# A change to a kernel

A Trainium2 kernel in raw Bass. Each change is traced through the code before it is run; then its result is given, and at the end why.

## The inputs

From the reference program:

~~~python
kernel_name = 'mk_xattn_ffn_d1_seqx_r4_293de5'
~~~

The reference program's inputs, by name, type and shape:

~~~text
x: float32 [2, 512, 512]
ctx_2048: float32 [2, 1024, 512]
L0_xattn_Wq: float32 [512, 512]
L0_xattn_bq: float32 [512]
L0_xattn_Wkv: float32 [512, 1024]
L0_xattn_bkv: float32 [1024]
L0_xattn_Wp: float32 [512, 512]
L0_xattn_bp: float32 [512]
L0_ffn_Wg: float32 [8, 512, 512]
L0_ffn_Wu: float32 [8, 512, 512]
L0_ffn_Wd: float32 [8, 512, 512]
L0_ffn_Wr: float32 [512, 8]
L0_ffn_temperature: float32 [1]
~~~

## The kernel

This version passes the check below. Parts that the changes do not touch are left out, as marked.

~~~python
import concourse.bass as bass
from concourse import mybir
from contextlib import ExitStack
import numpy as np
F32, F16, BF16 = mybir.dt.float32, mybir.dt.float16, mybir.dt.bfloat16
I16, I32 = mybir.dt.int16, mybir.dt.int32
ALU = mybir.AluOpType
ACT = mybir.ActivationFunctionType
AX = mybir.AxisListType
P = 128
T, S, D = 1024, 2048, 512
H, HD = 16, 32
HQ = 8
E, F = 8, 512
HALF = T // 2
DK = D // P
QT, KT = T // P, S // P
SG = S // 512
WS = 64.0
PS = 2.0 ** 14
SUBNORMAL = 2.0 ** 24
Q_BANKS = (4, 5, 7, 3)
LN255 = float(np.log(255.0))
HALVES = (slice(0, 2), slice(2, 4))
PASSES = ((0, 0), (0, 1), (1, 0))
LN_EPS = 1e-5
RSQRT_GUESS = 0x5F3759DF
GOLDEN_CENTER = float(1.0 / np.e)
GOLDEN_LOWER = float(0.5 - np.log(4.0 / 3.0))
GOLDEN_UPPER = 0.5
class Steps:
    def __init__(self, engine, sem, base=0, passed=None):
        self.engine, self.sem, self.base, self.n, self.passed = engine, sem, base, 0, passed
    def mark(self, instruction):
        self.n += 1
        instruction.then_inc(self.sem, 1)
        return self.n
    def after(self, n):
        self.engine.wait_ge(self.sem, self.base + n)
    def link(self, instruction):
        self.mark(instruction)
        self.engine.wait_ge(self.sem, self.base + self.n)
        if self.passed:
            self.passed()
def before(k, n):
    return max(k - n, 0) if isinstance(k, int) else k - n
def xattn_moe(nc, A_x, A_ctx, A_wq, A_bq, A_wkv, A_bkv, A_wp, A_bp, A_wg, A_wu, A_wd, A_wr, A_temp, out):
    x_t = A_x.rearrange("b (t p) d -> p (b t) d", p=P)
# ... lines 49 to 51 left out
    x1_rows = nc.dram_tensor("x1_rows", (T, 2 * D), F16, kind="Internal").ap()
    w_rows = [w.rearrange("e (c p) n -> e p c n", p=P) for w in (A_wg, A_wu, A_wd)]
    ctx = ExitStack()
    with ctx:
        def sb(name, shape, dt=F32):
            return ctx.enter_context(nc.sbuf_tensor(name, shape, dt))
        def sem(name):
            return ctx.enter_context(nc.semaphore(name))
# ... lines 60 to 62 left out
        spare = sb("spare", [P, 12288])
        work = sb("work", [P, 13824])
        resid = sb("resid", [P, QT, D])
        values_region = sb("values_region", [P, KT * D // 2])
        def view(region, at, words, dt, pattern=None, **dims):
            v = region[:, at:at + words]
            if dt != F32:
                v = v.bitcast(dt)
            return v.rearrange(pattern, **dims) if pattern else v
        key_parts = view(keys_region, 0, H * S // 4, F16, "p (h k) -> p h k", h=H // 2)
        q_int = view(query_region, 0, H * T // 4, F16, "p (h q) -> p h q", h=H // 2)
        v_int = view(values_region, 0, KT * D // 2, F16, "p (t d) -> p t d", t=KT)
        tok_T = view(token_region, 0, DK * T, F16, "p (k t) -> p k t", k=2 * DK)
        wkv_raw = view(token_region, 0, DK * 2 * D, F32, "p (c n) -> p c n", c=DK)
        wkv_hl = view(query_region, 0, DK * 2 * D, F16, "p (l c n) -> p l c n", l=2, c=DK)
        v_T = view(spare, 0, DK * S, F32, "p (m k) -> p m k", m=DK)
        wq_hl = view(spare, 8192, 2048, F16, "p (l c n) -> p l c n", l=2, c=DK)
        wp_raw = view(spare, 10240, 2048, F32, "p (c n) -> p c n", c=DK)
        ctx_T = view(work, 0, 8192, F16, "p (g s k t) -> p g s k t", g=SG, s=DK, k=2 * DK)
        ctx_raw = view(work, 8192, 2048, F32, "p (s d) -> p s d", s=DK)
        wq_raw = view(work, 8192, 2048, F32, "p (c n) -> p c n", c=DK)
        ctx_hl = view(work, 10240, 2048, F16, "p (s l d) -> p s l d", s=DK, l=2)
        bias_raw = view(work, 12288, 1024, F32, "p (n d) -> p n d", n=2)
        bias_hi = view(work, 13312, 512, F16, "p (n d) -> p n d", n=2)
        k_cut = [view(values_region, 512 * n, 512, F16, "p (h r d) -> p h r d", h=H, r=2) for n in range(2)]
        k_deq = [view(values_region, 1024 + 512 * n, 512, F32, "p (h d) -> p h d", h=H) for n in range(2)]
        k_int = [view(values_region, 2048 + 256 * n, 256, I16, "p (h d) -> p h d", h=H) for n in range(2)]
        x_norm = view(values_region, 2560, 512, F32)
        x_hl = view(values_region, 3072, 512, F16, "p (l d) -> p l d", l=2)
        bp_all = view(values_region, 3584, 512, F32)
        q_cut = [view(work, 12288 + 512 * n, 512, F16, "p (h r d) -> p h r d", h=H, r=2) for n in range(2)]
        q_i16 = [view(work, 13312 + 256 * n, 256, I16, "p (h d) -> p h d", h=H) for n in range(2)]
        v_i16 = view(work, 0, DK * S // 2, I16, "p (m k) -> p m k", m=DK)
        v_T_int = view(work, 4096, DK * S // 2, F16, "p (m k) -> p m k", m=DK)
        p_int = [view(work, 1024 * n, 1024, I16) for n in range(4)]
        p_bits = [view(work, 1024 * n, 1024, F16) for n in range(4)]
        staged = [view(spare, 6144 + 2048 * n, 2048, F32) for n in range(2)]
        p_T = [view(work, 4096 + 1024 * n, 1024, F16, "p (t q) -> p t q", t=KT) for n in range(4)]
        att = view(work, 8192, 512, F32)
        att_hl = view(work, 8704, 512, F16, "p (l d) -> p l d", l=2)
        att_T = view(work, 9216, 512, F16, "p (k t) -> p k t", k=2 * DK)
        q_now = view(work, 9728, 512, F16, "p (h q) -> p h q", h=H // 2)
        wp_hl = view(work, 10240, 2048, F16, "p (l c n) -> p l c n", l=2, c=DK)
        x1 = view(work, 12288, 512, F32)
        x1_norm = view(work, 12800, 512, F32)
        x1_hl = view(work, 13312, 512, F16, "p (l d) -> p l d", l=2)
        g_gt, g_eq = (view(work, 10240 + 512 * n, 512, F32, "p (t a b) -> p t a b", t=QT, a=E) for n in range(2))
        tok_w = view(work, 11264, QT * E * 5 // 2, BF16, "p (t e c) -> p t e c", t=QT, e=E)
        slot = view(work, 11424, QT * E, F32, "p (t e) -> p t e", t=QT)
        masks = view(work, 11488, (QT + 1) * E // 2, BF16)
        mask = masks[:, 0:QT * E].rearrange("p (t e) -> p t e", t=QT)
        w_raw = [view(spare, 2048 * m, 2048, F32, "p (c n) -> p c n", c=DK) for m in range(3)]
        w_hl = [[view(region, at + 2048 * m, 2048, F16, "p (l c n) -> p l c n", l=2, c=DK) for m in range(3)]
                for region, at in ((spare, 6144), (keys_region, 0))]
        y_out = view(keys_region, 6144, 2048, F32, "p (s d) -> p s d", s=DK)
        hid_T = [view(query_region, 2048 * c, 2048, F16, "p (l f t) -> p l f t", l=2, f=DK) for c in range(2)]
        x_sel_T = [view(work, 2048 * c, 2048, F16, "p (s k t) -> p s k t", s=DK, k=2 * DK) for c in range(2)]
        x_sel = [view(work, 4096 + 2048 * c, 2048, F16, "p (s n) -> p s n", s=DK) for c in range(2)]
        select = view(work, 8192, 2048, BF16, "p (t s) -> p t s", t=QT)
        e_work = resid[:, :, :].rearrange("p t d -> p (t d)")
        tanh_g = [view(e_work, 512 * n, 512, F32) for n in range(2)]
        gate_1 = [view(e_work, 1024 + 512 * n, 512, F32) for n in range(2)]
        hidden = [view(e_work, 2048 + 512 * n, 512, F32) for n in range(2)]
        scratch = sb("scratch", [P, P])
        bias_hl = sb("bias_hl", [P, 2, D], F16)
        bias_one = sb("bias_one", [P, P], F16)
        bv_col = sb("bv_col", [P, DK])
        wr_raw = sb("wr_raw", [P, DK, E])
        wr_hl = sb("wr_hl", [P, 2, DK, E], F16)
        temp = sb("temp", [P, 1])
        r_temp = sb("r_temp", [P, 1])
# ... lines 134 to 146 left out
        s_low = sb("s_low", [P, 2, 2])
        exp_bias = sb("exp_bias", [P, 2])
        p_sum = sb("p_sum", [P, H])
        p_rsum = sb("p_rsum", [P, HQ])
# ... lines 151 to 157 left out
        g_count = sb("g_count", [P, E])
        n_max = sb("n_max", [P, 1], I32)
        ones = sb("ones", [P, P], BF16)
        earlier = sb("earlier", [P, P], BF16)
        slot_row = sb("slot_row", [P, HALF], F16)
        token = sb("token", [P, 3, QT], I32)
        slot_now = sb("slot_now", [P, QT])
        slot_tok_f = sb("slot_tok_f", [P, DK])
        slot_tok = [sb(f"slot_tok{c}", [P, DK], I32) for c in range(2)]
        slot_w = [sb(f"slot_w{c}", [P, DK]) for c in range(2)]
        psum = ctx.enter_context(nc.psum_tensor("psum", [P, 8, 512], F32))
        def bank(b):
            return psum[:, b, :]
# ... lines 171 to 174 left out
        dve_passed, pe_passed, act_passed = sem("dve_passed"), sem("pe_passed"), sem("act_passed")
        const_ready = sem("const_ready")
        wkv_hi, wkv_ready, ctx_hi, ctx_cut = (sem(n) for n in ("wkv_hi", "wkv_ready", "ctx_hi", "ctx_cut"))
        ctxT_in = [sem(f"ctxT_in{t}") for t in range(DK)]
        bias_in, bias_cut, bias_ready = sem("bias_in"), sem("bias_cut"), sem("bias_ready")
        k_full, k_deq_ready, k_hi = sem("k_full"), sem("k_deq_ready"), sem("k_hi")
        k_out, k_cut_ready, kT_in = ([sem(f"{n}{b}") for b in range(2)] for n in ("k_out", "k_cut_ready", "kT_in"))
        v_full, v_max_done, v_scaled, v_rounded, v_halved, vT_in = (
            sem(n) for n in ("v_full", "v_max_done", "v_scaled", "v_rounded", "v_halved", "vT_in"))
        v_out = [sem(f"v_out{b}") for b in range(2)]
        ln_summed, ln_ready, x_norm_ready, x_hi, x_cut, xT_in, x_biased = (
            sem(n) for n in ("ln_summed", "ln_ready", "x_norm_ready", "x_hi", "x_cut", "xT_in", "x_biased"))
        wq_hi, wq_ready, wp_hi, wp_ready = (
            sem(n) for n in ("wq_hi", "wq_ready", "wp_hi", "wp_ready"))
        q_full = sem("q_full")
        q_out, q_cut_ready, qT_in = ([sem(f"{n}{b}") for b in range(2)] for n in ("q_out", "q_cut_ready", "qT_in"))
        scores_full, scores_taken, bias_made, exp_done = (
            sem(n) for n in ("scores_full", "scores_taken", "bias_made", "exp_done"))
        pv_done = sem("pv_done")
        probsT_in = [sem(f"probsT_in{b}") for b in range(4)]
        att_ready, att_cut, attT_in = (sem(n) for n in ("att_ready", "att_cut", "attT_in"))
        proj_full, proj_out, x1_added, x1T_in = (sem(n) for n in ("proj_full", "proj_out", "x1_added", "x1T_in"))
        att_hi, x1_normed, x1_hi, x1_cut = sem("att_hi"), sem("x1_normed"), sem("x1_hi"), sem("x1_cut")
        q_now_ready, x1_stats, pool_passed = (sem(n) for n in ("q_now_ready", "x1_stats", "pool_passed"))
        deviation_ready = sem("deviation_ready")
        logits_full = sem("logits_full")
        neg_exp, dist_ready, dist_exp = sem("neg_exp"), sem("dist_ready"), sem("dist_exp")
        tri_ready = sem("tri_ready")
        mask_ready, count_full, n_ready = sem("mask_ready"), sem("count_full"), sem("n_ready")
        w_in = [sem(f"w_in{m}") for m in range(3)]
        w_hi = [sem(f"w_hi{m}") for m in range(3)]
        w_ready = [sem(f"w_ready{m}") for m in range(3)]
        select_ready, list_full, slots_ready = sem("select_ready"), sem("list_full"), sem("slots_ready")
        gathered = [[sem(f"gathered{c}{t}") for t in range(DK)] for c in range(2)]
        selT_in = [sem(f"selT_in{c}") for c in range(2)]
        gate_full, up_full, tanh_ready = sem("gate_full"), sem("up_full"), sem("tanh_ready")
        hidden_ready = [sem(f"hidden_ready{b}") for b in range(2)]
# ... lines 212 to 218 left out
        def _(sp):
            def passed():
                sp.sem_inc(sp_passed, 1)
            def load_ctx(g):
                sp.dma_start(ctx_raw, ctx_g[bass.ds(g, 1)].rearrange("a p s d -> (a p) s d")).then_inc(ctx_in, 16)
            load_ctx(0)
            with nc.allow_non_contiguous_dma("small constants"):
                for row in (0, 32):
                    sp.dma_start(bias_raw[row:row + 1, 0, :], A_bkv[0:D].unsqueeze(0)).then_inc(bias_in, 16)
                    sp.dma_start(bias_raw[row:row + 1, 1, :], A_bq.unsqueeze(0)).then_inc(bias_in, 16)
                sp.dma_start(wkv_raw[:, :, 0:D], wkv_v[:, :, 0:D]).then_inc(wkv_in[0], 16)
                sp.dma_start(bv_col[:, :], A_bkv[D:2 * D].rearrange("(m p) -> p m", p=P)).then_inc(small_in, 16)
                sp.dma_start(wkv_raw[:, :, D:2 * D], wkv_v[:, :, D:2 * D]).then_inc(wkv_in[1], 16)
            def transpose_ctx(g):
                for t in range(DK):
                    if t in (0, DK // 2):
                        sp.wait_ge(ctx_cut, 2 * g + t // 2 + 1)
                        passed()
                    sp.dma_start_transpose(ctx_T[:, bass.ds(g, 1), t].rearrange("p a k t -> p (a k) t"),
                                           ctx_hl[:, t].rearrange("p l d -> p (l d)")).then_inc(ctxT_in[t], 16)
            def transpose_keys(i, b):
                sp.wait_ge(k_cut_ready[b], i + 1)
                passed()
                sp.dma_start_transpose(key_parts[:, :, bass.ds(i * 2 * P + b * P, P)], k_cut[b].rearrange("p h r d -> p (h r d)")
                                       ).then_inc(kT_in[b], 16)
            def transpose_x(j):
                sp.wait_ge(x_cut, j + 1)
                passed()
                sp.dma_start_transpose(tok_T[:, :, bass.ds(j * P, P)], x_hl.rearrange("p l d -> p (l d)")).then_inc(xT_in, 16)
            def key_pair(i):
                transpose_keys(i, 0)
                transpose_keys(i, 1)
                transpose_x(i)
# ... lines 252 to 272 left out
            for b in range(2):
                sp.wait_ge(kT_in[b], 16 * KT // 2)
            sp.wait_ge(xT_in, 16 * QT)
            sp.wait_ge(x_biased, QT)
            with sp.Fori(0, QT // 2) as i:
                for b in range(2):
                    sp.wait_ge(q_cut_ready[b], i + 1)
                    passed()
                    sp.dma_start_transpose(q_int[:, :, bass.ds(i * 2 * P + b * P, P)], q_cut[b].rearrange("p h r d -> p (h r d)")
                                           ).then_inc(qT_in[b], 16)
                sp.wait_ge(v_halved, i + 1)
                passed()
                sp.dma_start_transpose(v_int[:, :, bass.ds(i * P, P)], v_T_int[:, bass.ds(i, 1), :].rearrange("p a k -> p (a k)")
                                       ).then_inc(vT_in, 16)
            sp.wait_ge(vT_in, 16 * DK)
            def load_weights(k, e, matrices=range(3)):
                for m in matrices:
                    sp.wait_ge(w_ready[m], k)
                    passed()
                    src = w_rows[m][bass.ds(e, 1)].rearrange("a p c n -> (a p) c n")
                    sp.dma_start(w_raw[m], src).then_inc(w_in[m], 16)
            def transpose_attention(j):
                sp.wait_ge(att_cut, j + 1)
                passed()
                sp.dma_start_transpose(att_T, att_hl.rearrange("p l d -> p (l d)")).then_inc(attT_in, 16)
            def store_rows(j):
                sp.wait_ge(x1_cut, j + 1)
                passed()
                rows = x1_hl.rearrange("p l d -> p (l d)")
                sp.dma_start_transpose(tok_T[:, :, bass.ds(j * P, P)], rows).then_inc(x1T_in, 16)
                sp.dma_start(x1_rows[bass.ds(j * P, P), :], rows).then_inc(rows_stored, 16)
                sp.dma_start(out_rows[bass.ds(j * P, P), :], x1).then_inc(stored, 16)
            def transpose_tile(i, first, after_rows):
                for h in range(H):
                    u = H * i + h
                    sp.wait_ge(exp_done, u + 1)
                    passed()
                    if not first or h >= 4:
                        sp.wait_ge(pv_done, u - 3)
                        passed()
                    sp.dma_start_transpose(p_T[h % 4], p_bits[h % 4]).then_inc(probsT_in[h % 4], 16)
                    if first and h in (9, 11, 13):
                        sp.wait_ge(v_rounded, DK)
                        load_weights(0, 0, [(h - 9) // 2])
                    if h == 2 and after_rows:
                        store_rows(i - 2)
                    if h == 3 and not first:
                        transpose_attention(i - 1)
            transpose_tile(0, True, False)
            transpose_tile(1, False, False)
            with sp.Fori(2, QT) as i:
                transpose_tile(i, False, True)
            store_rows(QT - 2)
            transpose_attention(QT - 1)
            store_rows(QT - 1)
            def transpose_selected(i, par):
                for t in range(DK):
                    sp.wait_ge(gathered[par][t], 16 * i + 16)
                    if t == 0:
                        sp.wait_ge(up_full, DK * before(2 * i + par, 1))
                    passed()
                    sp.dma_start_transpose(x_sel_T[par][:, t], x_sel[par][:, t, :]).then_inc(selT_in[par], 16)
            def experts(k0):
                i0 = k0 // 2
                if k0:
                    load_weights(k0, 0)
                load_weights(k0 + 1, 1)
                transpose_selected(i0, 0)
                with sp.Fori(0, E // 2 - 1) as i:
                    transpose_selected(i + i0, 1)
                    load_weights(2 * i + 2 + k0, 2 * i + 2)
                    transpose_selected(i + 1 + i0, 0)
                    load_weights(2 * i + 3 + k0, 2 * i + 3)
                transpose_selected(E // 2 - 1 + i0, 1)
# ... lines 347 to 353 left out
        def _(pool):
            def passed():
                pool.sem_inc(pool_passed, 1)
            own = Steps(pool, pool_step)
# ... lines 358 to 377 left out
            def rsqrt_steps(own, var, y, t):
                own.link(nc.gpsimd.tensor_scalar(var, var, LN_EPS, None, ALU.add))
                own.link(nc.gpsimd.tensor_scalar(y.bitcast(I32), var.bitcast(I32), -0.5, float(RSQRT_GUESS), ALU.mult, ALU.add))
                for _ in range(3):
                    own.link(nc.gpsimd.tensor_tensor(t, y, y, ALU.mult))
                    own.link(nc.gpsimd.tensor_tensor(t, t, var, ALU.mult))
                    own.link(nc.gpsimd.tensor_scalar(t, t, -0.5, 1.5, ALU.mult, ALU.add))
                    own.link(nc.gpsimd.tensor_tensor(y, y, t, ALU.mult))
            def row(j):
                return resid[:, bass.ds(j, 1), :].rearrange("p a d -> p (a d)")
            def keys_low(j):
                for b in range(2):
                    pool.wait_ge(k_hi, 2 * j + b + 1)
                    nc.gpsimd.tensor_tensor(k_cut[b][:, :, 1, :], k_deq[b], k_cut[b][:, :, 0, :], ALU.subtract
                                            ).then_inc(k_cut_ready[b], 1)
            def x_low(j):
                pool.wait_ge(x_hi, j + 1)
                nc.gpsimd.tensor_tensor(x_hl[:, 1, :], x_norm, x_hl[:, 0, :], ALU.subtract).then_inc(x_cut, 1)
                nc.gpsimd.tensor_tensor(row(j), row(j), bp_all, ALU.add).then_inc(x_biased, 1)
            keys_low(0)
            pool.wait_ge(ln_summed, 1)
            own.mark(nc.gpsimd.tensor_copy(ln_mean[:, :], ln_mv[:, :, 0]))
            own.link(nc.gpsimd.tensor_copy(ln_a[:, :], ln_mv[:, :, 1]))
            rsqrt_steps(own, ln_a[:, :], ln_rstd[:, :], ln_b[:, :])
            pool.sem_inc(ln_ready, 1)
            pool.wait_ge(small_in, 64)
            x_low(0)
            with pool.Fori(1, QT) as j:
                keys_low(j)
                x_low(j)
            def queries_now(i, second):
                pairs = slice(DK * second, DK * second + DK)
                nc.gpsimd.tensor_copy(q_now[:, pairs, :], q_int[:, pairs, bass.ds(i * P, P)]).then_inc(q_now_ready, 1)
            norm_steps = 15
            def attention_lo(j):
                pool.wait_ge(att_hi, j + 1)
                nc.gpsimd.tensor_tensor(att_hl[:, 1, :], att, att_hl[:, 0, :], ALU.subtract).then_inc(att_cut, 1)
            def add_rows(j):
                for half in range(2):
                    columns = slice(256 * half, 256 * half + 256)
                    pool.wait_ge(proj_out, 2 * j + half + 1)
                    passed()
                    nc.gpsimd.tensor_tensor(x1[:, columns], x1[:, columns], row(j)[:, columns], ALU.add).then_inc(x1_added, 1)
            def deviation(j):
                add_rows(j)
                pool.wait_ge(x1_stats, j + 1)
                passed()
                own = Steps(pool, pool_step, norm_base + norm_steps * j, passed)
                own.link(nc.gpsimd.tensor_copy(ln1_var[:, :], ln1_mv[:, 1:2]))
                rsqrt_steps(own, ln1_var[:, :], ln1_y[:, :], ln1_t[:, :])
                assert own.n == norm_steps
            def normalise(j):
                deviation(j)
                nc.gpsimd.tensor_scalar(x1_norm, x1, ln1_mv[:, 0:1], ln1_y[:, :], ALU.subtract, ALU.mult).then_inc(x1_normed, 1)
                pool.wait_ge(x1_hi, j + 1)
                nc.gpsimd.tensor_tensor(x1_hl[:, 1, :], x1_norm, x1_hl[:, 0, :], ALU.subtract).then_inc(x1_cut, 1)
            def next_queries(i, second):
                pool.wait_ge(scores_full, 2 * H * (i - 1) + H * (1 + second))
                passed()
                queries_now(i, second)
            pool.wait_ge(wq_ready, 1)
            pool.wait_ge(qT_in[0], 16)
            queries_now(0, 0)
            queries_now(0, 1)
            own.base, own.n = own.base + own.n, 0
            pool.wait_ge(wp_hi, DK)
            for c in range(DK):
                own.link(nc.gpsimd.tensor_scalar(wp_raw[:, c, :], wp_raw[:, c, :], v_fold[:, c:c + 1], None, ALU.mult))
                nc.gpsimd.tensor_tensor(wp_hl[:, 1, c, :], wp_raw[:, c, :], wp_hl[:, 0, c, :], ALU.subtract).then_inc(wp_ready, 1)
            for b in range(2):
                pool.wait_ge(qT_in[b], 16 * QT // 2)
            next_queries(1, 0)
            norm_base = own.base + own.n
            with pool.Fori(0, QT - 2) as j:
                next_queries(j + 1, 1)
                attention_lo(j)
                next_queries(j + 2, 0)
                normalise(j)
            next_queries(QT - 1, 1)
            attention_lo(QT - 2)
            deviation(QT - 2)
            pool.sem_inc(deviation_ready, 1)
            def gather(i, par):
                k = 2 * i + par
                pool.wait_ge(slots_ready, k + 1)
                pool.wait_ge(selT_in[par], 64 * i)
                passed()
                for t in range(DK):
                    nc.gpsimd.indirect_dma_start(
                        x_sel[par][:, t, :], None, x1_rows, bass.IndirectOffsetOnAxis(ap=slot_tok[par][:, t:t + 1], axis=0)
                    ).then_inc(gathered[par][t], 16)
            def scatter(i, par):
                k = 2 * i + par
                for t in range(DK):
                    pool.wait_ge(y_ready[t % 2], 2 * k + t // 2 + 1)
                    if t == 0:
                        for other in y_added:
                            pool.wait_ge(other, 16 * k)
                    passed()
                    nc.gpsimd.indirect_dma_start(
                        out_rows, bass.IndirectOffsetOnAxis(ap=slot_tok[par][:, t:t + 1], axis=0), y_out[:, t, :], None,
                        compute_op=ALU.add).then_inc(y_added[t], 16)
            def experts(k0):
                i0 = k0 // 2
# ... lines 482 to 500 left out
        def _(act):
            def ctx_high(g):
                act.wait_ge(ctx_in, 16 * g + 16)
                for t in range(DK):
                    act.wait_ge(ctxT_in[t], 16 * g)
                act.sem_inc(act_passed, 1)
                for half in HALVES:
                    nc.scalar.activation(ctx_hl[:, half, 0, :], ctx_raw[:, half, :], ACT.Copy).then_inc(ctx_hi, 1)
            def wkv_high(n):
                act.wait_ge(wkv_in[n], 16)
                part = slice(n * D, (n + 1) * D)
                for half in HALVES:
                    nc.scalar.activation(wkv_hl[:, 0, half, part], wkv_raw[:, half, part], ACT.Copy, scale=WS).then_inc(wkv_hi, 1)
            ctx_high(0)
            act.wait_ge(const_ready, 3)
            act.wait_ge(bias_in, 64)
            nc.scalar.activation(bias_hl[0:1, :, :], bias_raw[0:1, :, :], ACT.Copy, scale=WS).then_inc(bias_cut, 1)
            wkv_high(0)
            nc.scalar.activation(bias_hi[32:33, :, :], bias_raw[32:33, :, :], ACT.Copy, scale=WS).then_inc(bias_cut, 1)
            wkv_high(1)
            act.wait_ge(small_in, 64)
            def key_group(g, following):
                for t in range(DK):
# ... lines 524 to 528 left out
                    nc.scalar.activation(v_T[:, t, bass.ds(g * 512, 512)], bank(2 + b), ACT.Identity,
                                         bias=bv_col[:, t:t + 1], scale=1.0 / WS).then_inc(v_out[b], 1)
                    if b:
                        j = 2 * g + t // 2
# ... lines 533 to 537 left out
            with act.Fori(0, SG - 1) as g:
                key_group(g, True)
            act.wait_ge(wq_in, 16)
            nc.scalar.activation(wq_hl[:, 0], wq_raw, ACT.Copy, scale=WS).then_inc(wq_hi, 1)
            key_group(SG - 1, False)
            act.wait_ge(v_scaled, 2)
            act.wait_ge(wp_in, 16)
            with act.Fori(0, QT // 2) as i:
                nc.scalar.activation(v_i16[:, bass.ds(i, 1), :].rearrange("p a k -> p (a k)"),
                                     v_T[:, bass.ds(i, 1), :].rearrange("p a k -> p (a k)"), ACT.Copy,
                                     scale=v_rstep[:, bass.ds(i, 1)]).then_inc(v_rounded, 1)
                nc.scalar.activation(wp_hl[:, 0, bass.ds(i, 1), :].rearrange("p a n -> p (a n)"),
                                     wp_raw[:, bass.ds(i, 1), :].rearrange("p a n -> p (a n)"), ACT.Copy,
                                     scale=v_fold[:, bass.ds(i, 1)]).then_inc(wp_hi, 1)
                for b in range(2):
                    act.wait_ge(q_out[b], i + 1)
# ... lines 554 to 556 left out
            def cut_weights(k, par, m):
                act.wait_ge(w_in[m], 16 * k + 16)
                nc.scalar.activation(w_hl[par][m][:, 0], w_raw[m], ACT.Copy, scale=WS).then_inc(w_hi[m], 1)
            def cut_attention(j):
                act.wait_ge(att_ready, 2 * j + 2)
                nc.scalar.activation(att_hl[:, 0, :], att, ACT.Copy).then_inc(att_hi, 1)
            def cut_rows(j):
                act.wait_ge(x1_normed, j + 1)
                act.wait_ge(x1T_in, 16 * j)
                act.wait_ge(rows_stored, 16 * j)
                nc.scalar.activation(x1_hl[:, 0, :], x1_norm, ACT.Copy).then_inc(x1_hi, 1)
            def take_projection(j, half):
                if half == 0:
                    act.wait_ge(stored, 16 * j)
                act.wait_ge(proj_full, 2 * j + half + 1)
                nc.scalar.activation(x1[:, 256 * half:256 * half + 256], bank(7)[:, 256:512], ACT.Copy, scale=1.0 / PS).then_inc(proj_out, 1)
            def attention_tile(i, first, after_rows):
                for h in range(H):
                    u = H * i + h
                    act.wait_ge(bias_made, u + 1)
                    if not first or h >= 4:
                        act.wait_ge(probsT_in[h % 4], 64 * i + 16 * (h // 4))
                    nc.scalar.activation(p_int[h % 4], staged[h % 2], ACT.Exp, bias=exp_bias[:, h % 2:h % 2 + 1], scale=-1.0,
                                         accum_out=p_sum[:, h:h + 1]).then_inc(exp_done, 1)
                    if h == 1 and after_rows:
                        cut_rows(i - 2)
                    if h == 3 and not first:
                        cut_attention(i - 1)
                    if h in (8, 12) and not first:
                        take_projection(i - 1, h // 12)
            attention_tile(0, True, False)
            attention_tile(1, False, False)
            with act.Fori(2, QT) as i:
                attention_tile(i, False, True)
            act.wait_ge(exp_done, H * QT)
            cut_weights(0, 0, 0)
            cut_rows(QT - 2)
            cut_attention(QT - 1)
            cut_weights(0, 0, 1)
            act.wait_ge(wp_ready, DK)
            cut_weights(0, 0, 2)
            cut_rows(QT - 1)
            act.wait_ge(logits_full, 1)
            nc.scalar.activation(g_inh[:, :, :], bank(2)[:, 0:QT * E].rearrange("p (t e) -> p t e", t=QT), ACT.Exp,
                                 scale=r_temp[:, 0:1]).then_inc(neg_exp, 1)
            act.wait_ge(dist_ready, 1)
            nc.scalar.activation(g_fb[:, :, :], g_dist[:, :, :], ACT.Exp, scale=-1.0 / 0.3).then_inc(dist_exp, 1)
            nc.scalar.activation(g_w[:, :, :], g_dist[:, :, :], ACT.Exp, scale=-1.0 / 0.1).then_inc(dist_exp, 1)
            def expert(i, par, following):
                k = 2 * i + par
                def hidden_hi(f):
                    act.wait_ge(hidden_ready[f % 2], 2 * k + f // 2 + 1)
                    nc.scalar.activation(hid_T[par][:, 0, f, :], hidden[f % 2], ACT.Copy).then_inc(hid_hi, 1)
                for f in range(DK):
# ... lines 611 to 613 left out
                    act.wait_ge(hidden_ready[f % 2], 2 * k + f // 2)
                    nc.scalar.activation(tanh_g[f % 2], bank(f % 2), ACT.Tanh, scale=0.5 / WS).then_inc(tanh_ready, 1)
                    if following and f in (1, 2):
                        cut_weights(k + 1, 1 - par, f - 1)
# ... lines 618 to 626 left out
            def experts(k0):
                i0 = k0 // 2
                if k0:
                    for m in range(3):
                        cut_weights(k0, 0, m)
                with act.Fori(0, E // 2 - 1) as i:
                    expert(i + i0, 0, True)
                    expert(i + i0, 1, True)
                expert(E // 2 - 1 + i0, 0, True)
                expert(E // 2 - 1 + i0, 1, False)
# ... lines 637 to 641 left out
        def _(dve):
            own = Steps(dve, dve_step)
            def heads(v):
                return v.rearrange("p (h d) -> p h d", h=H)
            def each(v):
                return v.unsqueeze(2).to_broadcast([P, H, HD])
            def ctx_low(g):
                for n, half in enumerate(HALVES):
                    dve.wait_ge(ctx_hi, 2 * g + n + 1)
                    dve.sem_inc(dve_passed, 1)
                    nc.vector.tensor_tensor(ctx_hl[:, half, 1, :], ctx_raw[:, half, :], ctx_hl[:, half, 0, :], ALU.subtract
                                            ).then_inc(ctx_cut, 1)
            def wkv_low(n):
                part = slice(n * D, (n + 1) * D)
                for m, half in enumerate(HALVES):
                    dve.wait_ge(wkv_hi, 2 * n + m + 1)
                    nc.vector.scalar_tensor_tensor(wkv_hl[:, 1, half, part], wkv_raw[:, half, part], WS, wkv_hl[:, 0, half, part],
                                                   ALU.mult, ALU.subtract).then_inc(wkv_ready, 1)
# ... lines 660 to 666 left out
            def keys(g, t, own):
                b = t % 2
                dve.wait_ge(k_full, 4 * g + t + 1)
                own.link(nc.vector.tensor_reduce(k_amax[:, :], heads(bank(b)), AX.X, ALU.max, apply_absolute_value=True))
                own.link(nc.vector.tensor_scalar(k_step[:, :], k_amax[:, :], 1.0 / 127.0, WS * 1e-8, ALU.mult, ALU.max))
                own.link(nc.vector.reciprocal(k_rstep[:, :], k_step[:, :]))
                nc.vector.tensor_tensor(k_int[b], heads(bank(b)), each(k_rstep[:, :]), ALU.mult).then_inc(k_out[b], 1)
                dve.wait_ge(k_out[b], 2 * g + t // 2 + 1)
                dve.wait_ge(k_cut_ready[b], 2 * g + t // 2)
                nc.vector.tensor_tensor(k_deq[b], k_int[b], each(k_step[:, :]), ALU.mult).then_inc(k_deq_ready, 1)
                dve.wait_ge(k_deq_ready, 4 * g + t + 1)
            def normalise_x(j):
                row = resid[:, bass.ds(j, 1), :].rearrange("p a d -> p (a d)")
                dve.wait_ge(ln_ready, 1)
                dve.wait_ge(x_cut, j)
                dve.sem_inc(dve_passed, 1)
                nc.vector.tensor_scalar(x_norm, row, ln_mean[:, bass.ds(j, 1)], ln_rstd[:, bass.ds(j, 1)],
                                        ALU.subtract, ALU.mult).then_inc(x_norm_ready, 1)
            def x_statistics(n, own):
                dve.wait_ge(x_in[n], 16)
                for t in range(n * QT // 2, (n + 1) * QT // 2):
                    own.mark(nc.vector.bn_stats(ln_stats[:, t, :], resid[:, t, :]))
                if n == 1:
                    dve.wait_ge(dve_step, own.base + own.n)
                    for t in range(QT):
                        ins = nc.vector.bn_aggr(ln_mv[:, t, :], ln_stats[:, t, :])
                    ins.then_inc(ln_summed, 1)
            def key_group(g, base, following, first=False):
                own = Steps(dve, dve_step, base)
                for t in range(DK):
# ... lines 697 to 758 left out
            def invert_sums(i, n, own):
                dve.wait_ge(exp_done, H * i + HQ * n + HQ)
                own.mark(nc.vector.reciprocal(p_rsum[:, :], p_sum[:, HQ * n:HQ * n + HQ]))
            def divide(i, n, own):
                dve.wait_ge(dve_step, own.base + own.n)
                dve.wait_ge(pv_done, H * i + HQ * n + HQ)
                if n == 0:
                    dve.wait_ge(att_cut, i)
                these = slice(HQ * n, HQ * n + HQ)
                nc.vector.scalar_tensor_tensor(heads(att)[:, these, :], bank(6 + n)[:, 0:HQ * HD].rearrange("p (h d) -> p h d", h=HQ),
                                               SUBNORMAL, p_rsum[:, :].unsqueeze(2).to_broadcast([P, HQ, HD]), ALU.mult, ALU.mult
                                               ).then_inc(att_ready, 1)
            def add_projection(j, half, source):
                columns = slice(256 * half, 256 * half + 256)
                dve.wait_ge(proj_full, 2 * j + half + 1)
                nc.vector.scalar_tensor_tensor(x1[:, columns], source, 1.0 / PS, resid[:, bass.ds(j, 1), columns].rearrange("p a d -> p (a d)"),
                                               ALU.mult, ALU.add).then_inc(x1_added, 1)
            def half_statistics(j, half, own):
                dve.wait_ge(x1_added, 2 * j + half + 1)
                own.mark(nc.vector.bn_stats(ln1_stats[:, half, :], x1[:, 256 * half:256 * half + 256]))
            def mean_and_variance():
                nc.vector.bn_aggr(ln1_mv[:, :], ln1_stats[:, :, :].rearrange("p n s -> p (n s)")).then_inc(x1_stats, 1)
            def cut_weights(k, par, m):
                dve.wait_ge(w_hi[m], k + 1)
                nc.vector.scalar_tensor_tensor(w_hl[par][m][:, 1], w_raw[m], WS, w_hl[par][m][:, 0],
                                               ALU.mult, ALU.subtract).then_inc(w_ready[m], 1)
            def attention_tile(i, base, first):
                own = Steps(dve, dve_step, base)
                for h in range(H):
# ... lines 788 to 808 left out
                    nc.vector.scalar_tensor_tensor(exp_bias[:, h % 2:h % 2 + 1], s_low[:, h % 2, 0:1], s_low[:, h % 2, 1:2], ln255[:, :],
                                                   ALU.min, ALU.add).then_inc(bias_made, 1)
                    if h == 15 and not first:
                        own.after(statistics)
# ... lines 813 to 822 left out
            def rows_low(j):
                dve.wait_ge(x1_hi, j + 1)
                nc.vector.tensor_tensor(x1_hl[:, 1, :], x1_norm, x1_hl[:, 0, :], ALU.subtract).then_inc(x1_cut, 1)
            dve.wait_ge(deviation_ready, 1)
            nc.vector.tensor_scalar(x1_norm, x1, ln1_mv[:, 0:1], ln1_y[:, :], ALU.subtract, ALU.mult).then_inc(x1_normed, 1)
            rows_low(QT - 2)
            divide(QT - 1, 1, own)
# ... lines 830 to 848 left out
            own.link(nc.vector.tensor_scalar(y, y, 1.0 / scale, None, ALU.mult))
            nc.vector.tensor_scalar(x1_norm, x1, mean, y, ALU.subtract, ALU.mult).then_inc(x1_normed, 1)
            rows_low(QT - 1)
            cut_weights(0, 0, 2)
            def tokens(v):
                return v.unsqueeze(2).to_broadcast([P, QT, E])
# ... lines 855 to 909 left out
            def select_tokens(own, e, first_slot):
                own.link(nc.vector.tensor_scalar(slot_now[:, :], slot[:, :, bass.ds(e, 1)].rearrange("p t a -> p (t a)"),
                                                 float(-first_slot), None, ALU.add))
                for t in range(QT):
                    ins = nc.vector.tensor_scalar(select[:, t, :], slot_row[:, :], slot_now[:, t:t + 1], None, ALU.is_equal)
                ins.then_inc(select_ready, 1)
            def slots(own, i, par):
                k = 2 * i + par
                dve.wait_ge(list_full, k + 1)
                dve.wait_ge(y_added[DK - 1], 16 * before(k, 1))
                parts = bank(7)[:, 0:5 * DK].rearrange("p (s c) -> p s c", c=5)
                own.link(nc.vector.tensor_reduce(slot_tok_f[:, :], parts[:, :, 0:2], AX.X, ALU.add))
                own.mark(nc.vector.tensor_copy(slot_tok[par][:, :], slot_tok_f[:, :]))
                nc.vector.tensor_reduce(slot_w[par][:, :], parts[:, :, 2:5], AX.X, ALU.add).then_inc(slots_ready, 1)
            def expert(i, par, base, e, first_slot, following):
                own = Steps(dve, dve_step, base)
                k = 2 * i + par
                after = (i, 1) if par == 0 else (i + 1, 0)
                def hidden_lo(f):
                    dve.wait_ge(hid_hi, DK * k + f + 1)
                    nc.vector.tensor_tensor(hid_T[par][:, 1, f, :], hidden[f % 2], hid_T[par][:, 0, f, :], ALU.subtract
                                            ).then_inc(hid_cut, 1)
# ... lines 932 to 971 left out
        def _(pe):
            def product(out, lhs, rhs, pieces=range(DK), start=True, stop=True):
                terms = [(c, a, b) for c in pieces for a, b in PASSES]
                for n, (c, a, b) in enumerate(terms):
                    ins = nc.tensor.matmul(out, lhs(a, c), rhs(b, c), start=start and n == 0, stop=stop and n == len(terms) - 1)
                return ins
            def add_bias(out, n):
                return nc.tensor.matmul(out, bias_one[0:33, :], bias_hl[0:33, n, :], start=False, stop=True)
            def keys(g, t):
                b = t % 2
                pe.wait_ge(ctxT_in[t], 16 * g + 16)
                pe.wait_ge(wkv_ready, 2)
                pe.wait_ge(k_out[b], 2 * g + t // 2)
                product(bank(b), lambda a, c: ctx_T[:, bass.ds(g, 1), t, a * DK + c, :].rearrange("p a t -> p (a t)"),
                        lambda b, c: wkv_hl[:, b, c, 0:D], stop=False)
                pe.wait_ge(const_ready, 3)
                pe.wait_ge(bias_ready, 1)
                add_bias(bank(b), 0).then_inc(k_full, 1)
            def values_T(g, t):
                b = t % 2
                for n in range(2, DK):
                    pe.wait_ge(ctxT_in[n], 16 * g + 16)
                pe.wait_ge(wkv_ready, 4)
                pe.wait_ge(v_out[b], 2 * g + t // 2)
                product(bank(2 + b), lambda a, c: wkv_hl[:, a, c, D + t * P:D + t * P + P],
                        lambda b, c: ctx_T[:, bass.ds(g, 1), :, b * DK + c, :].rearrange("p a s t -> p (a s) t")).then_inc(v_full, 1)
# ... lines 998 to 1007 left out
            with pe.Fori(0, QT // 4) as i:
                for n in range(4):
# ... lines 1010 to 1012 left out
                    if n == 3:
                        pe.wait_ge(v_out[1], 2 * SG)
                    pe.wait_ge(xT_in, 16 * t + 16)
                    pe.sem_inc(pe_passed, 1)
                    product(bank(Q_BANKS[n]), lambda a, c: tok_T[:, a * DK + c, bass.ds(t * P, P)], lambda b, c: wq_hl[:, b, c, :], stop=False)
                    add_bias(bank(Q_BANKS[n]), 1).then_inc(q_full, 1)
                for b in range(2):
                    pe.wait_ge(q_out[b], 2 * i + 1)
            for b in range(2):
                pe.wait_ge(kT_in[b], 16 * KT // 2)
            def values(i, h, after=False):
                n = h // HQ
                if h % HQ == 0:
                    pe.wait_ge(att_ready, 2 * i + n)
                if h in (6, 10) and after:
                    pe.wait_ge(proj_out, 2 * (i - 1) + (1 if h == 6 else 2))
                if not after and h == 0:
                    pe.wait_ge(vT_in, 16 * DK)
                pe.wait_ge(probsT_in[h % 4], 64 * i + 16 * (h // 4 + 1))
                at = h % HQ * HD
                for t in range(KT):
                    ins = nc.tensor.matmul(bank(6 + n)[:, at:at + HD], p_T[h % 4][:, t, :],
                                           v_int[:, t, h * HD:h * HD + HD], start=t == 0, stop=t == KT - 1)
                ins.then_inc(pv_done, 1)
            def project(out, j, first, columns):
                if first:
                    pe.wait_ge(wp_ready, DK)
                    pe.wait_ge(attT_in, 16 * j + 16)
                return product(out, lambda a, c: att_T[:, a * DK + c, :], lambda b, c: wp_hl[:, b, c, columns])
            def after_attention(j, h):
                if h in (8, 9, 12, 13):
                    half, piece = (h - 8) // 4, h % 4
                    if piece == 0:
                        pe.wait_ge(proj_out, 2 * j + half)
                    ins = project(bank(7)[:, 256 + piece * P:256 + piece * P + P], j, h == 8,
                                  slice(256 * half + piece * P, 256 * half + piece * P + P))
                    if piece:
                        ins.then_inc(proj_full, 1)
            def scores(i, h, first):
                u = H * i + h
                rows = slice(64 * (h % 2), 64 * (h % 2) + 64)
                if h % (H // 2) == 0:
                    pe.wait_ge(q_now_ready, 2 * i + h // (H // 2) + 1)
                if first and h == 0:
                    for b in range(2):
                        pe.wait_ge(q_out[b], QT // 2)
                for c in range(2):
                    n = 2 * h + c
                    if n >= 3:
                        pe.wait_ge(scores_taken, 2 * u + c - 2)
                    elif not first:
                        pe.wait_ge(scores_taken, 2 * u + c - (1, 1, 4)[n])
                    for piece in (2 * c, 2 * c + 1):
                        ins = nc.tensor.matmul(bank(2 * (n % 3) + piece % 2), q_now[rows, h // 2, :],
                                               key_parts[rows, h // 2, piece * 512:piece * 512 + 512], start=True, stop=True)
                    ins.then_inc(scores_full, 1)
            def attention_tile(i, first):
                for h in range(H):
                    scores(i, h, first)
                    if h >= 4:
                        values(i, h - 4, not first)
                    elif not first:
                        values(i - 1, h - 4 + H, True)
                    if not first:
                        after_attention(i - 1, h)
# ... lines 1078 to 1080 left out
            def logits(t):
                return product(bank(2)[:, t * E:t * E + E], lambda a, c: tok_T[:, a * DK + c, t * P:t * P + P],
                               lambda b, c: wr_hl[:, b, c, :])
# ... lines 1084 to 1089 left out
            for half in range(2):
                project(bank(half)[:, 0:256], QT - 1, half == 0, slice(256 * half, 256 * half + 256)).then_inc(proj_full, 1)
            pe.wait_ge(x1T_in, 16 * QT)
            logits(QT - 1).then_inc(logits_full, 1)
# ... lines 1094 to 1099 left out
            def list_slots(i, par, e):
                k = 2 * i + par
                pe.wait_ge(select_ready, k + 1)
                pe.wait_ge(slots_ready, k)
                for s in range(DK):
                    for t in range(QT):
                        ins = nc.tensor.matmul(bank(7)[:, 5 * s:5 * s + 5], select[:, t, s * P:s * P + P],
                                               tok_w[:, t, bass.ds(e, 1), :].rearrange("p a c -> p (a c)"),
                                               start=t == 0, stop=t == QT - 1)
                ins.then_inc(list_full, 1)
# ... lines 1110 to 1127 left out
                def down_product(t, pieces):
                    return product(bank(4 + t % 3), lambda a, d: hid_T[par][:, a, d, t * P:t * P + P],
                                   lambda b, d: down[:, b, d, :], pieces=pieces, start=0 in pieces, stop=DK - 1 in pieces)
# ... lines 1131 to 1141 left out
            def experts(k0):
                i0 = k0 // 2
                list_slots(i0, 0, 0)
                with pe.Fori(0, E // 2 - 1) as i:
                    expert(i + i0, 0, 2 * i, True)
                    expert(i + i0, 1, 2 * i + 1, True)
                expert(E // 2 - 1 + i0, 0, E - 2, True)
                expert(E // 2 - 1 + i0, 1, E - 1, False)
# ... lines 1150 to 1153 left out
_INS = ['x', 'ctx_2048', 'L0_xattn_Wq', 'L0_xattn_bq', 'L0_xattn_Wkv', 'L0_xattn_bkv', 'L0_xattn_Wp', 'L0_xattn_bp',
        'L0_ffn_Wg', 'L0_ffn_Wu', 'L0_ffn_Wd', 'L0_ffn_Wr', 'L0_ffn_temperature']
def kernel(**inputs):
# ... lines 1157 to 1162 left out
    for name in _INS:
        a = _np.ascontiguousarray(inputs[name])
        arrays[f"in_{name}_dram"] = a
        args.append(nc.dram_tensor(f"in_{name}_dram", a.shape, _mybir.dt.from_np(a.dtype), kind="ExternalInput").ap())
    out = nc.dram_tensor("out_0_dram", (2, 512, 512), _mybir.dt.float32, kind="ExternalOutput").ap()
# ... lines 1168 to 1171 left out
~~~

## The check

Each version is built for the chip and then run in the instruction-level simulator with its race detector on. The run must end, and the outputs must be finite and agree with the reference within bounds. A version can fail by a data race, a semaphore race, a deadlock, NaN or inf, wrong values, a read of memory that it has not written, or a refusal by the build. The simulator fills memory that was never written with NaN and refuses most reads of bytes that still belong to an earlier tile.

## Change 1, to the kernel above

~~~diff
--- before.py
+++ after.py
@@ -3,7 +3,7 @@
 from contextlib import ExitStack
 import numpy as np
 F32, F16, BF16 = mybir.dt.float32, mybir.dt.float16, mybir.dt.bfloat16
-I16, I32 = mybir.dt.int16, mybir.dt.int32
+U8, I16, I32 = mybir.dt.uint8, mybir.dt.int16, mybir.dt.int32
 ALU = mybir.AluOpType
 ACT = mybir.ActivationFunctionType
 AX = mybir.AxisListType
@@ -94,10 +94,13 @@
         q_i16 = [view(work, 13312 + 256 * n, 256, I16, "p (h d) -> p h d", h=H) for n in range(2)]
         v_i16 = view(work, 0, DK * S // 2, I16, "p (m k) -> p m k", m=DK)
         v_T_int = view(work, 4096, DK * S // 2, F16, "p (m k) -> p m k", m=DK)
-        p_int = [view(work, 1024 * n, 1024, I16) for n in range(4)]
-        p_bits = [view(work, 1024 * n, 1024, F16) for n in range(4)]
+        p_int = [view(work, 1024 * n, 1024, I16) for n in range(3)] + [view(work, 3072, 512, U8, "p (k c) -> p c k", c=2)]
+        p_bits = [view(work, 1024 * n, 1024, F16) for n in range(3)] + [view(work, 3072, 512, I16)]
+        pair_T = view(work, 3584, 512, I16, "p (t q) -> p t q", t=KT // 2)
+        pair_bytes = view(work, 3584, 512, U8, "p (t q c) -> p c t q", t=KT // 2, c=2)
         staged = [view(spare, 6144 + 2048 * n, 2048, F32) for n in range(2)]
         p_T = [view(work, 4096 + 1024 * n, 1024, F16, "p (t q) -> p t q", t=KT) for n in range(4)]
+        p_T_int = view(work, 4096 + 3072, 1024, I16, "p (c t q) -> p c t q", t=KT // 2, c=2)
         att = view(work, 8192, 512, F32)
         att_hl = view(work, 8704, 512, F16, "p (l d) -> p l d", l=2)
         att_T = view(work, 9216, 512, F16, "p (k t) -> p k t", k=2 * DK)
@@ -190,7 +193,7 @@
         q_out, q_cut_ready, qT_in = ([sem(f"{n}{b}") for b in range(2)] for n in ("q_out", "q_cut_ready", "qT_in"))
         scores_full, scores_taken, bias_made, exp_done = (
             sem(n) for n in ("scores_full", "scores_taken", "bias_made", "exp_done"))
-        pv_done = sem("pv_done")
+        pv_done, unpacked = sem("pv_done"), sem("unpacked")
         probsT_in = [sem(f"probsT_in{b}") for b in range(4)]
         att_ready, att_cut, attT_in = (sem(n) for n in ("att_ready", "att_cut", "attT_in"))
         proj_full, proj_out, x1_added, x1T_in = (sem(n) for n in ("proj_full", "proj_out", "x1_added", "x1T_in"))
@@ -308,9 +311,12 @@
                     sp.wait_ge(exp_done, u + 1)
                     passed()
                     if not first or h >= 4:
-                        sp.wait_ge(pv_done, u - 3)
+                        if h % 4 == 3:
+                            sp.wait_ge(unpacked, 4 * i + h // 4)
+                        else:
+                            sp.wait_ge(pv_done, u - 3)
                         passed()
-                    sp.dma_start_transpose(p_T[h % 4], p_bits[h % 4]).then_inc(probsT_in[h % 4], 16)
+                    sp.dma_start_transpose(pair_T if h % 4 == 3 else p_T[h % 4], p_bits[h % 4]).then_inc(probsT_in[h % 4], 16)
                     if first and h in (9, 11, 13):
                         sp.wait_ge(v_rounded, DK)
                         load_weights(0, 0, [(h - 9) // 2])
@@ -412,14 +418,19 @@
             def attention_lo(j):
                 pool.wait_ge(att_hi, j + 1)
                 nc.gpsimd.tensor_tensor(att_hl[:, 1, :], att, att_hl[:, 0, :], ALU.subtract).then_inc(att_cut, 1)
-            def add_rows(j):
-                for half in range(2):
-                    columns = slice(256 * half, 256 * half + 256)
-                    pool.wait_ge(proj_out, 2 * j + half + 1)
+            def unpack(i, h, first=False):
+                pool.wait_ge(probsT_in[3], 64 * i + 16 * (h // 4 + 1))
+                passed()
+                if not first:
+                    pool.wait_ge(pv_done, H * i + h - 3)
                     passed()
-                    nc.gpsimd.tensor_tensor(x1[:, columns], x1[:, columns], row(j)[:, columns], ALU.add).then_inc(x1_added, 1)
+                nc.gpsimd.tensor_copy(p_T_int, pair_bytes).then_inc(unpacked, 1)
+            def add_rows(j, half):
+                columns = slice(256 * half, 256 * half + 256)
+                pool.wait_ge(proj_out, 2 * j + half + 1)
+                passed()
+                nc.gpsimd.tensor_tensor(x1[:, columns], x1[:, columns], row(j)[:, columns], ALU.add).then_inc(x1_added, 1)
             def deviation(j):
-                add_rows(j)
                 pool.wait_ge(x1_stats, j + 1)
                 passed()
                 own = Steps(pool, pool_step, norm_base + norm_steps * j, passed)
@@ -446,17 +457,33 @@
                 nc.gpsimd.tensor_tensor(wp_hl[:, 1, c, :], wp_raw[:, c, :], wp_hl[:, 0, c, :], ALU.subtract).then_inc(wp_ready, 1)
             for b in range(2):
                 pool.wait_ge(qT_in[b], 16 * QT // 2)
+            unpack(0, 3, True)
             next_queries(1, 0)
+            unpack(0, 7)
+            unpack(0, 11)
             norm_base = own.base + own.n
             with pool.Fori(0, QT - 2) as j:
                 next_queries(j + 1, 1)
+                unpack(j, 15)
                 attention_lo(j)
+                unpack(j + 1, 3)
                 next_queries(j + 2, 0)
+                add_rows(j, 0)
+                unpack(j + 1, 7)
+                add_rows(j, 1)
+                unpack(j + 1, 11)
                 normalise(j)
             next_queries(QT - 1, 1)
+            unpack(QT - 2, 15)
             attention_lo(QT - 2)
+            unpack(QT - 1, 3)
+            add_rows(QT - 2, 0)
+            unpack(QT - 1, 7)
+            add_rows(QT - 2, 1)
+            unpack(QT - 1, 11)
             deviation(QT - 2)
             pool.sem_inc(deviation_ready, 1)
+            unpack(QT - 1, 15)
             def gather(i, par):
                 k = 2 * i + par
                 pool.wait_ge(slots_ready, k + 1)
@@ -576,7 +603,8 @@
                     act.wait_ge(bias_made, u + 1)
                     if not first or h >= 4:
                         act.wait_ge(probsT_in[h % 4], 64 * i + 16 * (h // 4))
-                    nc.scalar.activation(p_int[h % 4], staged[h % 2], ACT.Exp, bias=exp_bias[:, h % 2:h % 2 + 1], scale=-1.0,
+                    scores = staged[h % 2].rearrange("p (c k) -> p c k", c=2) if h % 4 == 3 else staged[h % 2]
+                    nc.scalar.activation(p_int[h % 4], scores, ACT.Exp, bias=exp_bias[:, h % 2:h % 2 + 1], scale=-1.0,
                                          accum_out=p_sum[:, h:h + 1]).then_inc(exp_done, 1)
                     if h == 1 and after_rows:
                         cut_rows(i - 2)
@@ -1028,7 +1056,10 @@
                     pe.wait_ge(proj_out, 2 * (i - 1) + (1 if h == 6 else 2))
                 if not after and h == 0:
                     pe.wait_ge(vT_in, 16 * DK)
-                pe.wait_ge(probsT_in[h % 4], 64 * i + 16 * (h // 4 + 1))
+                if h % 4 == 3:
+                    pe.wait_ge(unpacked, 4 * i + h // 4 + 1)
+                else:
+                    pe.wait_ge(probsT_in[h % 4], 64 * i + 16 * (h // 4 + 1))
                 at = h % HQ * HD
                 for t in range(KT):
                     ins = nc.tensor.matmul(bank(6 + n)[:, at:at + HD], p_T[h % 4][:, t, :],
~~~

### Trace

1. Hunks in order.
 - `U8` dtype added.
 - `p_int[3]` becomes a 512-word U8 view at work 3072, indexed `p c k`; `p_bits[3]` is the same 512 words as I16. `pair_T` (I16) and `pair_bytes` (U8) are at 3584..4096. `p_T_int` (I16) is at 7168..8192, the bytes of `p_T[3]`.
 - Semaphore `unpacked` added.
 - SP: for h%4==3 it waits `unpacked` instead of `pv_done`, and transposes into `pair_T`.
 - Pool: `unpack` added; `add_rows` split by half and taken out of `deviation`; the new calls are interleaved.
 - ACT: for h%4==3 the input is viewed `p (c k) -> p c k`.
 - PE: `values` waits `unpacked` for h%4==3.

2. Does the layout carry each key to its place? ACT reads `staged` element c*1024+k and writes byte 2k+c, so I16 element k of `p_bits[3]` holds keys k and 1024+k. The transpose takes [128,1024] into [128,8,128]: `pair_T[p,t,q]` is element t*128+p of query q. `pair_bytes` has strides c=1, t=256, q=2 bytes, in total 2*8*128 = 2048 bytes = 512 words. The copy writes index c*8+t, so block c*8+t at partition p holds key c*1024+t*128+p = (c*8+t)*128+p. That is the order `p_T[3][:, t, :]` needs. The I16 result 0..255, read as F16, is the subnormal that `SUBNORMAL` undoes, as for the other heads.

3. Do the values fit a byte? `exp_bias` is a minimum plus `ln255` and the exponent is bias minus the score, so the largest result is about 255. The 165 ULP that the Trainium skill (ScalarE: Activation LUTs) measures for exp is under 0.01 here, far from 255.5. The lines that form `s_low` are left out; the constant itself aims at 255. `accum_out` sums the fp32 results, as that skill's tables page states, so `p_sum` does not depend on the output dtype.

4. Operand legality. ACT writes U8 into SBUF, not PSUM, and a 1-byte dtype may start anywhere. Pool touches only SBUF, with three free dims. The transpose is issued from SP, 2-byte, 128 partitions, SBUF destination; its start 3584*4 is 32-byte aligned. The DMA page lists bf16 and fp16 as the 2-byte dtypes; I16 is the same width and the move is of bits, so some doubt stays here. Source and destination agree in dtype.

5. First use and old data. work 0..4096 held `v_i16`, and 4096..8192 held `v_T_int`. SP passes `sp.wait_ge(vT_in, 16 * DK)` before any probability transpose. `unpack(0,3,True)` waits `probsT_in[3]` >= 16, a DMA issued after that, so its write of `p_T_int` is ordered. `pair_T` is written by that same DMA before it is read.

6. Reuse of the three buffers.
 - `p_bits[3]`: ACT at h=7 waits `probsT_in[3]` >= 64i+16, so the read by DMA h=3 is over.
 - `pair_T`: SP at (i,7) waits `unpacked` >= 4i+1, the completion of unpack(i,3); at (i,3), i>0, >= 4i, unpack(i-1,15).
 - `p_T[3]`: unpack(i,h) waits `pv_done` >= 16i+h-3. For (0,7) that is 4, heads 0..3 done; for (1,3) it is 16, head 15 of tile 0; for (7,15) it is 124, head 11 of tile 7.
 - PE waits 4i+h//4+1: 1 for (0,3), 4 for (0,15), 32 for (7,15). Total unpacks: 3 in the prologue, 4 in each of 6 trips, 5 in the tail = 32. It matches.

7. Can other increments satisfy the wait on `probsT_in[3]`? DMA n+1 is issued only after `unpacked` >= n, thus after Pool's wait for DMA n. One DMA is in flight on that semaphore. `unpacked` and `pv_done` each rise from one engine only.

8. Deadlock, first tile. Pool: unpack(0,3), then `next_queries(1,0)` on `scores_full` 16. PE at step 7 issues `scores` before `values(0,3)`, so neither order blocks. unpack(0,7) needs `pv_done` 4 (PE step 7) and DMA 7, which needs `unpacked` 1. unpack(0,11) needs 8 (step 11, fed by unpack 7) and DMA 11 with `unpacked` 2. Then `next_queries(1,1)` wants 32: scores(0,15) precedes values(0,11) at step 15. unpack(0,15) needs 12, step 15.

9. Middle trip, j with i=j+1. `attention_lo(j)` needs all PV of tile j, and unpack(j,15) stands before it. unpack(i,3) wants PV(j,15), PE step 3. `next_queries(j+2,0)` wants scores(i,7), ahead of values(i,3). `add_rows(j,0)` wants `proj_out` 2j+1: ACT after exp 8, PE project at step 9; step 11 is the first that needs unpack(i,7). exp 8 needs DMA 4 only, and SP's DMA 7 needs unpack(i,3). Fine.
 `add_rows(j,1)` wants `proj_out` 2j+2: PE step 13, behind values(i,7) at 11, which unpack(i,7) has fed. values(i,8) wants `att_ready` 2i+1, which needs PV 7. exp 12 needs DMA 8. unpack(i,11) is first needed at PE step 15 and by DMA 15, so it comes in time.

10. Does `normalise(j)` in front of unpack(i,15) close a cycle? It waits `x1_stats`, made after DVE's head 15, then `x1_hi`, which ACT gives after exp(i+1,1). exp(i+1,0) and (i+1,1) need DMAs (i,12), (i,13) and scores(i+1,0..1). The second half of `q_now` is not needed before head 8, and the first half was made by `next_queries(j+2,0)`. PE steps 0 and 1 run values(i,12) and (i,13). None needs unpack(i,15); PE first needs it at step 3. SP's DMA (i,15) needs unpack(i,11), already issued. DVE's place for `divide(·,1)` is in the left-out part of `attention_tile`; PV 15 follows scores(·,3), which waits `scores_taken` through the first part of head 2, so that divide was already later than head 1 is taken. No cycle in the printed lines.

11. Tail: unpack(7,11) precedes `deviation(6)`; `deviation_ready` is raised, then unpack(7,15) runs. Before DVE's `divide(QT-1, 1, own)`, DVE waits for `deviation_ready` and `x1_hi`, neither of which needs unpack 15. The gathers that overwrite work 4096.. come after `slots_ready`, behind all of PV.

12. Pool neighbours: `unpack` works partition by partition, so no Q7 core reads another's partitions. The split `add_rows` keeps two `x1_added` increments per tile in order, and `deviation` still makes 15 steps.

13. Nothing found breaks. The riskiest access is Pool's write of `p_T_int` over a tile PE may be reading, closed by `pool.wait_ge(pv_done, H * i + h - 3)`. Remaining doubt: I16 in the DMA transpose, the 3-D ACT output with `accum_out`, and DVE's unseen order. The forecast is a pass.

Verdict before the run: it passes the check (chance of passing: 83 in 100).

### Result

The version passed the check. It also gave the right result on a Trainium2 chip.

## Why change 1 passed

A near version produced NaN or inf:

~~~text
NonfiniteError: work has 4058 nan elements, 3.09600830078125%
~~~

From that version to this one:

~~~diff
--- before.py
+++ after.py
@@ -96,6 +96,6 @@
         v_T_int = view(work, 4096, DK * S // 2, F16, "p (m k) -> p m k", m=DK)
         p_int = [view(work, 1024 * n, 1024, I16) for n in range(3)] + [view(work, 3072, 512, U8, "p (k c) -> p c k", c=2)]
-        p_bits = [view(work, 1024 * n, 1024, F16) for n in range(3)] + [view(work, 3072, 512, F16)]
-        pair_T = view(work, 3584, 512, F16, "p (t q) -> p t q", t=KT // 2)
+        p_bits = [view(work, 1024 * n, 1024, F16) for n in range(3)] + [view(work, 3072, 512, I16)]
+        pair_T = view(work, 3584, 512, I16, "p (t q) -> p t q", t=KT // 2)
         pair_bytes = view(work, 3584, 512, U8, "p (t q c) -> p c t q", t=KT // 2, c=2)
         staged = [view(spare, 6144 + 2048 * n, 2048, F32) for n in range(2)]
~~~

The risk is in the packed form itself. Through `"p (k c) -> p c k"`, word k holds key k in its low byte and key 1024+k in its high byte. A high byte of 124 to 127 or 252 to 255 sets every fp16 exponent bit, so with a nonzero mantissa the word, viewed as F16, is a NaN. Probabilities scaled towards 255 reach those bytes. The printed version types both ends of the transpose as integers: `[view(work, 3072, 512, I16)]` and `pair_T = view(work, 3584, 512, I16, ...)`. No 16-bit pattern is then non-finite. `pair_bytes` takes the bytes apart, and `p_T_int` writes values with a zero high byte, which `p_T[3]` reads as finite fp16.

The near version differs only in F16 on those two views. Its message counts 4058 NaNs as 3.09600830078125%, hence 131072 elements = 128 × 1024, the shape of either view. The likely access is the transpose that reads `p_bits[3]`; the message names only `work`. The rule, that the checker judges an operand as the dtype of its view, is inferred from the message and the two differing lines; the message does not state it. A transpose that only moves bits would keep the data on a chip (inferred; near version not run there).

Reuse of `p_T[3]` is held by `pool.wait_ge(pv_done, H * i + h - 3)`, and reuse of `pair_T` by `sp.wait_ge(unpacked, 4 * i + h // 4)`.

The trace in hindsight. The forecast was right. Steps 2, 6 and 8 to 10 decided it: byte order, reuse waits and Pool's place in the cycle; their counts hold on recount (16, 4, 8, 12, 32 and 124 among them). The trace has a gap: no step asks what a packed pair means as fp16. Steps 4 and 13 list I16 in the transpose only as a doubt, while it is what keeps the run finite. The result settles that doubt, and the 3-D ACT output with `accum_out`. Step 3 rested on the unseen `s_low` lines, step 10 on the left-out part of `attention_tile`, and step 11 partly on unseen lines before `slots_ready`.

To carry over. When a change packs two bytes into one 16-bit word, check the dtype of every view that carries the packed word, the source and destination of a DMA transpose included: as fp16, a high byte of 124 to 127 or 252 to 255 can read as NaN in the checker.
